# A change to a kernel

A Trainium2 kernel in raw Bass. Each change is traced through the code before it is run; then its result is given, and at the end why.

## The inputs

The reference program's inputs, by name, type and shape:

~~~text
L0_attn_x: float32 [16, 256, 128]
L0_attn_A_log: float32 [128, 16]
L0_attn_D_param: float32 [128]
L0_attn_W_bc: float32 [128, 32]
L0_attn_W_dt: float32 [128, 64]
L0_attn_W_dtproj: float32 [64, 128]
L0_attn_b_dtproj: float32 [128]
L0_ffn_gate_w: float32 [8, 128]
L0_ffn_w1: float32 [8, 128, 512]
L0_ffn_b1: float32 [8, 512]
L0_ffn_w2: float32 [8, 512, 128]
L0_ffn_b2: float32 [8, 128]
L1_attn_W_Q: float32 [128, 128]
L1_attn_W_K: float32 [128, 128]
L1_attn_W_V: float32 [128, 128]
L1_ffn_gamma: float32 [128]
L1_ffn_beta: float32 [128]
L1_ffn_Wg: float32 [8, 128]
L1_ffn_bg: float32 [8]
L1_ffn_W1: float32 [8, 512, 128]
L1_ffn_b1: float32 [8, 512]
L1_ffn_W2: float32 [8, 128, 512]
L1_ffn_b2: float32 [8, 128]
~~~

## The kernel

This version passes the check below. Parts that the changes do not touch are left out, as marked.

~~~python
from contextlib import ExitStack
import concourse.bass as bass
from concourse import mybir
ALU = mybir.AluOpType
ACT = mybir.ActivationFunctionType
AX_X = mybir.AxisListType.X
F32, F16, BF16 = mybir.dt.float32, mybir.dt.float16, mybir.dt.bfloat16
I32, U32 = mybir.dt.int32, mybir.dt.uint32
P = 128
SEQ, SLEN, D = 16, 256, 128
NTOK = SEQ * SLEN
TILES = NTOK // P
GROUPS = 8
TG = TILES // GROUPS
GC = TG * P
NS = 16
RANK = 64
NE = 8
HID = 512
HC = HID // P
HEADS, HD = 16, 8
LN_EPS = 1e-5
TOP_EPS = (1e-9, 1e-8)
BLOCKS = 72
TICKS = ((0, 7, 10, 11, 11, 11, 11, 11), (9,) * GROUPS)
LATE = 6
# ... lines 27 to 39 left out
XIN = 4
XR = 8
RR = 4
AHEAD = 4
PAIRS = 2 * TILES
# ... lines 45 to 47 left out
assert BLOCKS >= 2 * TILES + NE - 1 and all(sum(t) == BLOCKS for t in TICKS) and BLOCKS % XR == 0 and XR % 2 == 0 and BLOCKS % RR == 0
CLOSE = sum(TICKS[0][:-1]) + NS
class Steps:
    def __init__(self, eng, sem):
        self.eng, self.sem, self.n = eng, sem, 0
# ... lines 53 to 55 left out
    def wait(self):
        self.eng.wait_ge(self.sem, self.n)
    def seq(self, ins):
        self.done(ins)
        self.wait()
def build(nc, a, out):
    ctx = ExitStack()
    with ctx:
        def sb(name, shape, dt=F32):
            return ctx.enter_context(nc.sbuf_tensor(name, shape, dt))
        def ps(name, shape, dt=F32):
            return ctx.enter_context(nc.psum_tensor(name, shape, dt))
        def sem(name):
            return ctx.enter_context(nc.semaphore(name))
# ... lines 70 to 75 left out
        x = sb("x", [P, TILES, D])
        xT = sb("xT", [P, NTOK])
        big = sb("big", [P, NTOK])
        parts = sb("parts", [P, NTOK], BF16)
        decay = sb("decay", [P, NS, GC])
        c_ring = sb("c_ring", [P, 2, GC])
        work = sb("work", [P, 8, GC])
# ... lines 83 to 87 left out
        b1_parts = sb("b1_parts", [P, P], F16)
# ... lines 89 to 92 left out
        arena = sb("arena", [P, 9 * HID // 2])
        res = sb("res", [P, RR, D])
        b1 = sb("b1", [P, 2 * 2 * NE * HC])
        idf = sb("idf", [P, P])
        idh = sb("idh", [P, P], F16)
# ... lines 98 to 107 stand in the diff
        wqkv = sb("wqkv", [P, 3 * D])
        gb = sb("gb", [P, 2, D])
        cols = sb("cols", [P, 2 + NS])
        avec = sb("avec", [P, NS])
        bgate = sb("bgate", [P, NE])
        stats = sb("stats", [P, TILES, 6])
        mean = sb("mean", [P, TILES])
        vare = sb("vare", [P, TILES])
        rstd = sb("rstd", [P, TILES])
        ntmp = sb("ntmp", [P, TILES])
        more = sb("more", [P, TILES])
        logits = sb("logits", [P, TILES, NE])
        mask = sb("mask", [P, TILES * NE], BF16)
        count = sb("count", [P, P])
        count_h = sb("count_h", [P, P], BF16)
        row_f = sb("row_f", [P, 1])
        topw = sb("topw", [P, 2, TILES])
        pair_of = sb("pair_of", [P, BLOCKS], I32)
        row_of = sb("row_of", [P, BLOCKS], I32)
        eid = sb("eid", [1, BLOCKS], I32)
        pb = ps("pb", [P, 4, GC])
        ph = ps("ph", [P, 2, HID])
# ... lines 130 to 136 stand in the diff
        s_stage = [sem(f"s_stage{i}") for i in range(8)]
        s_rout = [sem(f"s_rout{i}") for i in range(2)]
        s_rhi, s_rlo = sem("s_rhi"), sem("s_rlo")
        s_zero = sem("s_zero")
        s_low1, s_high1, s_inv, s_idx = sem("s_low1"), sem("s_high1"), sem("s_inv"), sem("s_idx")
# ... lines 142 to 147 left out
        s_dve = sem("s_dve")
        s_const = sem("s_const")
        s_aexp = sem("s_aexp")
        s_avec = sem("s_avec")
        s_whi, s_wlo = sem("s_whi"), sem("s_wlo")
        s_var, s_rstd = sem("s_var"), sem("s_rstd")
        s_xn = sem("s_xn")
        s_xnT = sem("s_xnT")
# ... lines 156 to 162 stand in the diff
        s_delta = sem("s_delta")
        s_mask, s_rank = sem("s_mask"), sem("s_rank")
        s_expin, s_expout = sem("s_expin"), sem("s_expout")
        s_topw = sem("s_topw")
        s_slot = sem("s_slot")
        s_lows = sem("s_lows")
        s_bb = sem("s_bb")
        s_cT = sem("s_cT")
# ... lines 171 to 195 left out
        count_i, row_i = arena[:, 0:P].bitcast(I32), arena[:, P:P + 1].bitcast(I32)
        at_f = mask[:, :].bitcast(F32).rearrange("p (k q) -> p k q", k=2)
        var2, rstd2, tmp2 = (stats[:, :, :].rearrange("p t c -> p (t c)")[:, i * TILES:(i + 1) * TILES] for i in range(3))
        empty = stats[:, :, :].rearrange("p t c -> p (t c)")[:, 0:BLOCKS]
        hid_f = arena[:, 0:FR * HID].rearrange("p (r c) -> p r c", r=FR)
        hid = arena[:, 0:2 * HID].rearrange("p (r c) -> p r c", r=2)
# ... lines 202 to 204 left out
        tmp_a, tmp_b = (arena[:, 2 * HID + k * GC:2 * HID + (k + 1) * GC] for k in range(2))
        yT = work[:, 7, :]
        q_of, v_of = (work[:, 0, :], work[:, 7, :]), (work[:, 2, :], work[:, 6, :])
        work_all = work[:, :, :].rearrange("p a c -> p (a c)")
        xn = work_all.rearrange("p (t c) -> p t c", c=D)
# ... lines 210 to 220 stand in the diff
            return bass.ds(g * GC + t * P, P)
        def col(i):
            return bass.ds(i, 1)
        def ticks_of(l, g):
            return range(sum(TICKS[l][:g]), sum(TICKS[l][:g + 1]))
        def inverted_at(c):
            return 3 + 2 * c
        def po_of(l, b):
            return pb[:, 3, 0:D] if l == 1 and b % 2 else po[:, 0:D]
        def turned(par):
            return ph[:, 0, :] if par else py
        def logs(g):
            return tmp_b if g % 2 else tmp_a
        def results(l, i):
            return big[:, i * GC:(i + 1) * GC] if l else decay[:, i, :]
        def highs(e, c):
            for i in range(CHUNK):
                q = c * CHUNK + i
                ins = e.tensor_scalar(high_one[:, c % 2, i, :], count_h[:, 0:BLOCKS], at_f[:, 1, q:q + 1],
# ... lines 240 to 254 left out
        def tick_at(g, n):
            if g == GROUPS - 1:
                return CLOSE - NS + n
            first = LATE if g == 1 else 0
            here = ticks_of(0, g)
            for i, tick in enumerate(here):
                if n == first + (2 * i + 1) * (NS - first) // (2 * len(here)):
# ... lines 262 to 269 left out
            return of
        @block.sync
        def _(e):
            part = TILES // XIN
            for i in range(XIN):
# ... lines 275 to 285 stand in the diff
                      for k in range(2) for l in range(2)]
            small += [(gbc[:, 0:1], a["gamma"].rearrange("o d -> d o")), (gbc[:, 1:2], a["beta"].rearrange("o d -> d o"))]
            assert len(small) == SMALL
            for dst, src in small:
                e.dma_start(dst, src).then_inc(s_small, 16)
# ... lines 291 to 303 left out
            for dst, src in ((wqkv[:, :], a["wqkv"]), (gb[:, 0, :], a["gamma"].to_broadcast([P, D])),
                             (gb[:, 1, :], a["beta"].to_broadcast([P, D]))):
                e.dma_start(dst, src).then_inc(s_late, 16)
            for l in range(2):
                for g in range(GROUPS):
                    e.wait_ge(s_rlo, l * GROUPS + g + 1)
                    e.dma_start(rows_dram[l][g * GC:(g + 1) * GC, :].rearrange("(t p) c -> p t c", p=P),
                                rows[:, g % 2, :, :]).then_inc(s_rout[g % 2], 16)
                    if l == 0:
                        e.wait_ge(s_cT, g + 1)
                        e.dma_start(c_dram[:, group(g)], c_stage[112:128, g % 2, :]).then_inc(s_cst[g % 2], 16)
# ... lines 315 to 317 left out
                if l == 0:
# ... lines 319 to 322 left out
                    for g in range(GROUPS):
                        for n in range(NS):
# ... lines 325 to 329 left out
                            e.dma_start(c_row(at), c_dram[n:n + 1, group(g)].to_broadcast([P, GC]))\
# ... lines 331 to 335 left out
                for turn_ in range(0, GROUPS // BACK):
                    for q in range(BACK):
                        g = turn_ * BACK + q
                        e.wait_ge(s_x1, g + (1 + l * GROUPS))
                        for k in range(2):
                            e.dma_start(results(l, 2 * q + k).rearrange("p (t c) -> p t c", t=TG),
                                        res_dram[l][bass.ds(g * GC + k * NTOK, GC), :].rearrange(
                                            "(t p) c -> p t c", p=P)).then_inc(s_back[q], 16)
        @block.gpsimd
        def _(e):
            st = Steps(e, s_pool)
            e.memset(ones[:, :], 1.0)
            e.memset(idf[:, :], 0.0)
            e.memset(idh[:, :], 0.0)
            e.memset(upper[:, :], 1.0)
            e.memset(pick[:, :], 0.0)
            e.memset(chosen[:, :], 0.0)
            e.memset(b2_parts[:, :], 0.0)
            e.iota(count_i, pattern=[[1, P]], base=0, channel_multiplier=0)
            st.seq(e.iota(row_i, pattern=[[0, 1]], base=0, channel_multiplier=1))
            e.affine_select(out=idf[:, :], in_=idf[:, :], compare_op=ALU.not_equal, fill=1.0, base=0,
                            pattern=[[-1, P]], channel_multiplier=1)
            e.affine_select(out=idh[:, :], in_=idh[:, :], compare_op=ALU.not_equal, fill=1.0, base=0,
# ... lines 359 to 367 stand in the diff
            e.memset(eid[:, :], 0).then_inc(s_const, 1)
            e.wait_ge(s_small, 16 * SMALL)
            e.tensor_copy(b2_parts[0:2 * NE, :], b2_raw[0:2 * NE, :])
            st.seq(e.tensor_copy(b2_parts[64:64 + 2 * NE, :], b2_raw[64:64 + 2 * NE, :]))
            e.tensor_tensor(b2_parts[64:64 + 2 * NE, :], b2_raw[64:64 + 2 * NE, :], b2_parts[64:64 + 2 * NE, :],
                            ALU.subtract).then_inc(s_b2p, 1)
            e.wait_ge(s_b2p, 1)
            def rows_low(l, g):
                e.wait_ge(s_rhi, l * GROUPS + g + 1)
                hi, lo = (rows[:, g % 2, :, k * D:(k + 1) * D] for k in range(2))
                e.tensor_tensor(lo, (xf if l else xn)[:, g * TG:(g + 1) * TG, :], hi, ALU.subtract).then_inc(s_rlo, 1)
            for i in range(2 * NE):
# ... lines 380 to 382 left out
                sl = slice(i * HID, (i + 1) * HID)
                e.tensor_tensor(w1l[:, sl], stage[:, i % 8, 0:HID], w1h[:, sl], ALU.subtract).then_inc(s_wlo, 1)
            e.wait_ge(s_wlo, 2 * NE)
            e.memset(starts, 0.0).then_inc(s_zero, 1)
            for l in range(2):
# ... lines 388 to 405 left out
                def send(b):
                    e.wait_ge(s_res, l * BLOCKS + b + 1)
                    e.indirect_dma_start(res_dram[l], bass.IndirectOffsetOnAxis(pair_of[:, b:b + 1], 0),
                                         res[:, b % RR, :], None, bounds_check=NRES - 1,
# ... lines 410 to 430 left out
                    for b in range(AHEAD):
                        fetch(b)
                for tick in range(BLOCKS + DRAIN) if l else range(CLOSE, BLOCKS + DRAIN):
                    blocks_tick(tick)
        @block.scalar
# ... lines 436 to 446 stand in the diff
                e.wait_ge(s_back[q], g // BACK * 32 + (32 + l * (32 * GROUPS // BACK)))
                for t in range(TG):
                    at = results(l, 2 * q + 1)[:, t * D:(t + 1) * D]
                    ins = e.activation(at, at, ACT.Identity, scale=topw[:, 1, col(g * TG + t)])
                ins.then_inc(s_scl, 1)
# ... lines 452 to 476 stand in the diff
                        st.done(e.activation(logs(k), logs(k), ACT.Exp, scale=-1.0))
                    st.wait()
                    for k in (g - 1, g):
                        e.activation(logs(k), logs(k), ACT.Ln, bias=1.0).then_inc(s_soft, 1)
            def weights_high(i):
                e.wait_ge(s_stage[i % 8], 32 if i >= NE else 16)
                sl = slice(i * HID, (i + 1) * HID)
                e.copy(w1h[:, sl], stage[:, i % 8, 0:HID]).then_inc(s_whi, 1)
            def rows_high(l, g):
                if l == 0:
                    e.wait_ge(s_xn, g + 1)
                else:
                    e.wait_ge(s_gb, g + 1)
# ... lines 490 to 507 stand in the diff
            def decay_of(g, n):
                e.wait_ge(s_scan, g * NS + (n + 1))
                inner = [v.rearrange("p (s t) -> p s t", t=SLEN)[:, :, 1:SLEN] for v in (decay[:, n, :], big[:, group(g)])]
                e.activation(inner[0], inner[1], ACT.Exp, scale=avec[:, n:n + 1]).then_inc(s_a, 1)
            def block_in(l, b):
                pair = (l * BLOCKS + b) // 2
                e.wait_ge(s_xr, pair + 1)
                if pair >= 2:
                    e.wait_ge(s_l1, 2 * pair - 2)
                e.copy(xrT[:, pair % 2, :], px[:, 0:4 * D]).then_inc(s_xrout, 1)
            def block_gelu(l, b):
# ... lines 519 to 522 left out
                e.activation(hid_f[:, b % FR, :], ph[:, b % 2, :], ACT.Gelu).then_inc(s_gelu, 1)
            def block_out(l, b):
# ... lines 525 to 527 left out
                e.copy(res[:, b % RR, :], po_of(l, b)).then_inc(s_res, 1)
# ... lines 529 to 535 left out
            def lows(c):
# ... lines 537 to 539 left out
                for i in range(CHUNK):
                    q = c * CHUNK + i
                    ins = e.activation(low_one[:, c % 2, i, :], count_h[:, :], ACT.Abs, scale=-1.0,
                                       bias=at_f[:, 0, q:q + 1])
                st.seq(ins)
                one = low_one[:, c % 2, :, :].rearrange("p i c -> p (i c)")
                e.activation(one, one, ACT.Relu, scale=-1.0, bias=1.0).then_inc(s_lows, 1)
# ... lines 547 to 565 left out
            e.wait_ge(s_avec, 1)
            lows(0)
            for n in range(NS):
                decay_of(0, n)
            due = []
            for g in range(GROUPS):
                scan_group(g, due)
            e.wait_ge(s_const, 1)
# ... lines 574 to 580 stand in the diff
                                       bias=ntmp[:, col(g * TG + t)], scale=rstd[:, col(g * TG + t)])
                ins.then_inc(s_xn, 1)
# ... lines 583 to 589 stand in the diff
                    g = pair * 2 + par
                    e.wait_ge(s_xnT, g + (GROUPS + 1))
                    e.copy(xT[:, group(g)], turned(par)).then_inc(s_xT, 1)
                    normalise(g + 2)
            for g in range(GROUPS - 2, GROUPS):
                e.wait_ge(s_xnT, g + (GROUPS + 1))
                e.copy(xT[:, group(g)], turned(g % 2)).then_inc(s_xT, 1)
            def add_normalised(g):
                for t in range(TG):
                    ins = e.activation(x_all[:, tile(g, t)], x_all[:, tile(g, t)], ACT.Identity,
                                       bias=ntmp[:, col(g * TG + t)], scale=more[:, col(g * TG + t)])
# ... lines 601 to 605 left out
            def v_out(g):
# ... lines 607 to 609 left out
                e.copy(v_of[g % 2].rearrange("p (t c h) -> p t c h", t=TG, c=HD),
                       pb[:, 2, :].rearrange("p (t h c) -> p t c h", t=TG, c=HD)).then_inc(s_v, 1)
            def head_exps(g):
                for k, at in enumerate((q_of[g % 2], work[:, 1, :])):
                    e.wait_ge(s_qks, g * 2 + (k + 2))
                    e.activation(at, at, ACT.Exp).then_inc(s_qke, 1)
# ... lines 616 to 630 left out
            for g in range(GROUPS + 2):
                if g < GROUPS:
                    weight(1, g)
                if g >= 2:
                    e.wait_ge(s_x1, g - 2 + (GROUPS + BACK + 1))
                    e.dma_start(out[bass.ds((g - 2) * GC, GC), :].rearrange("(t p) d -> p t d", p=P),
                                x[:, bass.ds((g - 2) * TG, TG), :]).then_inc(s_out, 16)
            e.wait_ge(s_out, 16 * GROUPS)
        @block.tensor
# ... lines 640 to 646 stand in the diff
                ins.then_inc(s_xnT, 1)
            def gate_logits(l, g, src):
                for t in range(TG):
                    at = (g * TG + t) * NE
                    ins = e.matmul(po[:, at:at + NE], src[:, tile(g, t)], gate1[:, :] if l else gate[:, 0, :],
                                   start=True, stop=True)
                ins.then_inc(s_lg, 1)
            def ranks(l):
                e.wait_ge(s_mask, l + 1)
# ... lines 656 to 687 stand in the diff
                if at >= 3:
                    e.wait_ge(s_scan, NS + at - 2)
                spread(g, n, at % 3, s_bb, 0)
            def y_sum(g, n):
                at = g * NS + n
# ... lines 693 to 699 left out
                e.matmul(py, idf[:, :], product_row(g * NS + n), start=(n == 0), stop=(n == NS - 1))\
# ... lines 701 to 711 left out
            def block_up(l, b, expert):
# ... lines 713 to 718 left out
                e.matmul(ph[:, b % 2, :].rearrange("p (c t) -> p c t", c=HC), b1_parts[:, :],
                         chosen[:, bass.ds(en * HC + l * NE * HC, HC)].unsqueeze(2).to_broadcast([P, HC, P]),
                         start=True, stop=False)
                for c in range(HC):
                    w = bass.ds(en * HID + (l * NE * HID + c * P), P)
                    o = ph[:, b % 2, c * P:(c + 1) * P]
# ... lines 725 to 728 left out
            def block_down(l, b, expert):
# ... lines 730 to 735 left out
                e.matmul(o, chosen[:, bass.ds(en + l * NE, 1)].to_broadcast([P, P]), b2_parts[:, :],
# ... lines 737 to 756 left out
            def to_tokens(g):
                e.wait_ge(s_yT, g + 1)
                for t in range(TG):
                    ins = e.transpose(py[:, t * P:(t + 1) * P], yT[:, t * P:(t + 1) * P], idf[:, :])
                ins.then_inc(s_yTT, 1)
            def scan_group(g, expert):
                for n in range(NS):
# ... lines 764 to 770 left out
                    if n == LATE and g == 1:
                        e.wait_ge(s_b1p, 1)
# ... lines 773 to 795 left out
            for g in range(GROUPS):
# ... lines 797 to 800 left out
                if g > 0:
                    e.wait_ge(s_xT, g + GROUPS)
                    gate_logits(1, g - 1, xT)
            e.wait_ge(s_xT, 2 * GROUPS)
            gate_logits(1, GROUPS - 1, xT)
            e.wait_ge(s_late, 48)
            def head_products(g):
# ... lines 808 to 810 left out
                for t in range(TG):
                    for k in range(3):
                        ins = e.matmul(pb[:, k, t * D:(t + 1) * D], xT[:, tile(g, t)], wqkv[:, k * D:(k + 1) * D],
# ... lines 814 to 831 left out
        def _(e):
            st = Steps(e, s_dve)
            e.sem_inc(s_scan, NS)
            e.sem_inc(s_x1, BACK)
            for free in (s_delta, s_att, s_qks, s_tran):
                e.sem_inc(free, 1)
            def stats_of(src, g):
                for t in range(TG):
# ... lines 840 to 861 stand in the diff
                                          mean[:, col(g * TG + t)],
                                          rstd[:, col(g * TG + t)], ALU.subtract, ALU.mult)
                return ins
            def lows(l, c):
                if c >= 2:
# ... lines 867 to 869 left out
                for i in range(CHUNK if l else 0):
                    q = c * CHUNK + i
                    e.tensor_scalar(low_one[:, c % 2, i, :], count_h[:, :], at_f[:, 0, q:q + 1], None,
# ... lines 873 to 877 left out
                e.tensor_scalar(high_row[:, c % 2, :, :].rearrange("p i c -> p (i c)"),
                                high_one[:, c % 2, :, :].rearrange("p i c -> p (i c)"), 0.0, row_f[:, 0:1],
                                ALU.is_gt, ALU.mult).then_inc(s_low1, 1)
            def rows_at(l):
# ... lines 882 to 884 left out
                st.seq(e.scalar_tensor_tensor(out=pair_of[:, :], in0=v, scalar=float(-P), in1=empty,
                                              op0=ALU.add, op1=ALU.add))
                e.tensor_scalar(row_of[:, :], pair_of[:, :], NTOK - 1, None, ALU.bitwise_and).then_inc(s_idx, 1)
            def route(l):
                full, scratch = [P, TILES, NE], [0]
# ... lines 890 to 892 left out
                def tk(v):
                    return v.rearrange("p (t k) -> p t k", t=TILES)
                top, topi = tk(place(256)), tk(place(256).bitcast(U32))
                two, first, second, spare = tk(place(64)), tk(place(256)), tk(place(256)), tk(place(256))
                totals, upto, dest = tk(place(256)), tk(place(256)), tk(place(256))
                over, per, ends, base = (place(n) for n in (NE * TILES, NE, NE, NE))
# ... lines 899 to 902 left out
                sums, second_e = place(TILES), place(TILES)
                for t in range(TILES):
                    ins = e.max(top[:, t, :], logits[:, t, :])
                st.seq(ins)
                for t in range(TILES):
# ... lines 908 to 910 left out
                number = count[:, 0:NE].unsqueeze(1).to_broadcast(full)
                e.tensor_tensor(first, number, two[:, :, 0:1].to_broadcast(full), ALU.is_equal)
                st.seq(e.tensor_tensor(second, number, two[:, :, 1:2].to_broadcast(full), ALU.is_equal))
                e.tensor_tensor(tk(mask[:, :]), first, second, ALU.add).then_inc(s_mask, 1)
                e.tensor_tensor(logits[:, :, :], logits[:, :, :], top[:, :, 0:1].to_broadcast(full),
                                ALU.subtract).then_inc(s_expin, 1)
                e.wait_ge(s_rank, l + 1)
                rank, tot = tk(py[:, 0:TILES * NE]), tk(py[:, TILES * NE:2 * TILES * NE])
                st.seq(e.tensor_copy(totals, tot))
                for n in range(NE):
                    ins = e.tensor_tensor_scan(upto[:, :, n], ones[:, 0:TILES], totals[:, :, n], 0.0, ALU.mult, ALU.add)
                st.seq(ins)
                st.seq(e.tensor_scalar(base, upto[:, TILES - 1, :], 1.0 / P, None, ALU.mult))
                over3 = over.rearrange("p (k j) -> p k j", k=NE)
                st.seq(e.tensor_tensor(over3, base.unsqueeze(2).to_broadcast([P, NE, TILES]),
                                       count[:, 0:TILES].unsqueeze(1).to_broadcast([P, NE, TILES]), ALU.is_gt))
                st.seq(e.tensor_reduce(per, over3, AX_X, ALU.add))
                st.seq(e.tensor_tensor_scan(ends, ones[:, 0:NE], per, 0.0, ALU.mult, ALU.add))
                st.seq(e.tensor_tensor(base, ends, per, ALU.subtract))
                st.seq(e.tensor_scalar(base, base, float(P), None, ALU.mult))
                st.seq(e.tensor_tensor(dest, rank, upto, ALU.add))
                st.seq(e.tensor_tensor(dest, dest, totals, ALU.subtract))
                st.seq(e.tensor_tensor(dest, dest, base.unsqueeze(1).to_broadcast(full), ALU.add))
                for k, chosen in enumerate((first, second)):
                    st.seq(e.tensor_tensor(spare, chosen, dest, ALU.mult))
                    st.seq(e.tensor_reduce(slotf[:, k, :], spare, AX_X, ALU.add))
# ... lines 937 to 941 left out
                st.seq(e.tensor_tensor(hits3, count[0:1, 0:BLOCKS].unsqueeze(2).to_broadcast([1, BLOCKS, NE]),
                                       ends[0:1, :].unsqueeze(1).to_broadcast([1, BLOCKS, NE]), ALU.is_ge))
                st.seq(e.tensor_reduce(hit[0:1, :], hits3, AX_X, ALU.add))
# ... lines 945 to 948 left out
                e.tensor_reduce(sums, logits[:, :, :], AX_X, ALU.add)
                st.seq(e.tensor_tensor(spare, second, logits[:, :, :], ALU.mult))
                st.seq(e.tensor_reduce(second_e, spare, AX_X, ALU.add))
                st.seq(e.scalar_tensor_tensor(out=sums, in0=sums, scalar=TOP_EPS[l], in1=second_e,
                                              op0=ALU.mult, op1=ALU.add))
                st.seq(e.tensor_scalar(sums, sums, 1.0, None, ALU.add))
                st.seq(e.reciprocal(topw[:, 0, :], sums))
                e.tensor_tensor(topw[:, 1, :], topw[:, 0, :], second_e, ALU.mult).then_inc(s_topw, 1)
                e.wait_ge(s_topw, l + 1)
            def combine(l, turn_, q):
                g = turn_ * BACK + q
                e.wait_ge(s_back[q], turn_ * 32 + (32 + l * (32 * GROUPS // BACK)))
                for t in range(TG):
                    at = x_all[:, tile(g, t)]
                    ins = e.scalar_tensor_tensor(out=at, in0=results(l, 2 * q)[:, t * D:(t + 1) * D],
                                                 scalar=topw[:, 0, col(g * TG + t)], in1=at,
                                                 op0=ALU.mult, op1=ALU.add)
                st.seq(ins)
                e.wait_ge(s_scl, l * GROUPS + g + 1)
# ... lines 968 to 998 stand in the diff
                e.tensor_tensor(big[:, group(g)], big[:, group(g)], log, ALU.add).then_inc(s_delta, 1)
                st.seq(e.engine_nop())
# ... lines 1001 to 1010 stand in the diff
                g = pair * 2
                normalise(work_all, x_all, g + 2).then_inc(s_xn, 1)
                scan_input(g + 1)
                above_zero(g + 1)
                normalise(work_all, x_all, g + 3).then_inc(s_xn, 1)
                scan_input(g + 2)
# ... lines 1017 to 1026 stand in the diff
            route(0)
            def block_out(l, b):
                at = l * BLOCKS + b
                e.wait_ge(s_l2, at + 1)
                if at >= RR:
                    e.wait_ge(s_sent[b % RR], 16 * (at // RR))
                e.tensor_copy(res[:, b % RR, :], po[:, 0:D]).then_inc(s_res, 1)
# ... lines 1034 to 1037 left out
            def drive(g, n):
                at = g * NS + n
                e.wait_ge(s_bb, at + 1)
                e.tensor_tensor(pb[:, at % 3, :], dx, pb[:, at % 3, :], ALU.mult).then_inc(s_bx, 1)
            def scan(g, n):
# ... lines 1043 to 1049 left out
                e.tensor_tensor_scan(product_row(at), decay[:, n, :], pb[:, at % 3, :],
                                     0.0, ALU.mult, ALU.add).then_inc(s_scan, 1)
# ... lines 1052 to 1057 left out
            def join(at):
                e.wait_ge(s_prod, single(at - 1))
                e.wait_ge(s_second, pairs(at))
                e.tensor_tensor(product_row(at - 1), product_row(at - 1), product_row(at), ALU.add).then_inc(s_pair, 1)
            def begin_scan(g):
                st.seq(e.tensor_tensor(dx, big[:, group(g)], xT[:, group(g)], ALU.mult))
                drive(g, 0)
            def skip_in(g):
                e.wait_ge(s_ysum, single(g * NS + NS - 1))
                e.scalar_tensor_tensor(out=yT, in0=xT[:, group(g)], scalar=cols[:, 1:2], in1=py,
                                       op0=ALU.mult, op1=ALU.add).then_inc(s_yT, 1)
            def end_scan(g):
                e.wait_ge(s_yTT, g + 1)
                e.tensor_tensor(x_all[:, group(g)], x_all[:, group(g)], py, ALU.add).then_inc(s_att, 1)
# ... lines 1072 to 1103 left out
            begin_scan(0)
            for g in range(GROUPS):
                scan_group(g)
            for turn_ in range(0, GROUPS // BACK):
                for q in range(BACK):
# ... lines 1109 to 1115 stand in the diff
            st.seq(e.tensor_tensor(tmp2, rstd[:, :], rstd[:, :], ALU.mult))
# ... lines 1117 to 1123 stand in the diff
            st.seq(e.tensor_scalar(tmp2, tmp2, -0.5, 1.5, ALU.mult, ALU.add))
            st.seq(e.tensor_tensor(rstd2, rstd2, tmp2, ALU.mult))
            e.wait_ge(s_late, 48)
            def scaled(g):
                e.wait_ge(s_xn, g + (GROUPS + 1))
                for t in range(TG):
                    at, i = tile(g, t), g * TG + t
                    ins = e.scalar_tensor_tensor(out=big[:, at], in0=work_all[:, at], scalar=rstd2[:, i:i + 1],
                                                 in1=gb[:, 0, :], op0=ALU.mult, op1=ALU.mult)
                ins.then_inc(s_xf, 1)
            def shifted(g):
                e.wait_ge(s_xf, g + 1)
                v = big[:, group(g)].rearrange("p (t c) -> p t c", t=TG)
                e.tensor_tensor(v, v, gb[:, 1, :].unsqueeze(1).to_broadcast([P, TG, D]), ALU.add).then_inc(s_gb, 1)
# ... lines 1138 to 1143 left out
            st.seq(e.tensor_tensor(logits[:, :, :], po[:, 0:TILES * NE].rearrange("p (t k) -> p t k", t=TILES),
                                   rstd2.unsqueeze(2).to_broadcast([P, TILES, NE]), ALU.mult))
            st.seq(e.tensor_tensor(logits[:, :, :], logits[:, :, :],
                                   bgate[:, :].unsqueeze(1).to_broadcast([P, TILES, NE]), ALU.add))
# ... lines 1148 to 1154 left out
            def head_shift(g):
                psq = pb[:, 0, :].rearrange("p (c d) -> p c d", d=HD)
                psk = pb[:, 1, :].rearrange("p (t h d) -> p t d h", t=TG, d=HD)
# ... lines 1158 to 1160 left out
                e.tensor_tensor(q_of[g % 2].rearrange("p (c d) -> p c d", d=HD), psq,
                                qmax.unsqueeze(2).to_broadcast([P, TG * HEADS, HD]), ALU.subtract).then_inc(s_qks, 1)
                e.tensor_tensor(k_.rearrange("p (t d h) -> p t d h", t=TG, d=HD), psk,
                                kmax.rearrange("p (t d) -> p t d", t=TG).unsqueeze(3).to_broadcast(
                                    [P, TG, HD, HEADS]), ALU.subtract).then_inc(s_qks, 1)
            def head_state(g):
                e.wait_ge(s_qke, g * 2 + 2)
                e.wait_ge(s_v, g + 2)
                e.tensor_reduce(qsum, q_of[g % 2].rearrange("p (c d) -> p c d", d=HD), AX_X, ALU.add)
                st.seq(e.tensor_reduce(ksum, k_.rearrange("p (c h) -> p c h", h=HEADS), AX_X, ALU.add))
                e.reciprocal(qsum, qsum)
                st.seq(e.reciprocal(ksum, ksum))
                for t in range(TG):
                    heads_last = product[:, 0, t, :].rearrange("p (d c h) -> p d c h", d=HD, c=HD)
                    kt = k_[:, t * D:(t + 1) * D].rearrange("p (d h) -> p d h", d=HD).unsqueeze(2).to_broadcast(last)
                    vt = v_of[g % 2][:, t * D:(t + 1) * D].rearrange("p (c h) -> p c h", c=HD).unsqueeze(1)\
                        .to_broadcast(last)
                    st.seq(e.tensor_tensor(heads_last, kt, vt, ALU.mult))
                    st.done(e.tensor_reduce(raw[:, t * HD * HD:(t + 1) * HD * HD].rearrange("p (d c) -> p d c", c=HD),
                                            heads_last, AX_X, ALU.add))
                st.wait()
                e.tensor_tensor(t_[:, 0:TG * HD * HD].rearrange("p (t c d) -> p t d c", t=TG, d=HD),
                                raw.rearrange("p (t d c) -> p t d c", t=TG, d=HD),
                                ksum.rearrange("p (t d) -> p t d", t=TG).unsqueeze(3).to_broadcast(
                                    [P, TG, HD, HD]), ALU.mult).then_inc(s_tran, 1)
                e.wait_ge(s_tran, g + 2)
            def head_out(g):
                for t in range(TG):
                    qt = q_of[g % 2][:, t * D:(t + 1) * D].rearrange("p (h d) -> p h d", d=HD).unsqueeze(2)\
                        .to_broadcast(full)
                    tt = t_[:, t * HD * HD:(t + 1) * HD * HD].rearrange("p (c d) -> p c d", d=HD)\
                        .unsqueeze(1).to_broadcast(full)
                    st.seq(e.tensor_tensor(product[:, 1, t, :].rearrange("p (h c d) -> p h c d", d=HD, c=HD),
                                           qt, tt, ALU.mult))
                    st.done(e.tensor_reduce(o_[:, t * D:(t + 1) * D],
                                            product[:, 1, t, :].rearrange("p (c d) -> p c d", d=HD), AX_X, ALU.add))
                st.wait()
                o3 = o_.rearrange("p (c d) -> p c d", d=HD)
                st.seq(e.tensor_tensor(o3, o3, qsum.unsqueeze(2).to_broadcast([P, TG * HEADS, HD]), ALU.mult))
                e.tensor_tensor(x_all[:, group(g)], x_all[:, group(g)], o_, ALU.add).then_inc(s_att, 1)
# ... lines 1201 to 1210 left out
def kernel(**inputs):
# ... lines 1212 to 1218 left out
    arrays = {
        "x": v[L0 + "x"].reshape(NTOK, D), "A_log": v[L0 + "A_log"], "D_param": v[L0 + "D_param"].reshape(D, 1),
        "W_bc": v[L0 + "W_bc"], "W_dt": v[L0 + "W_dt"], "W_dtproj": v[L0 + "W_dtproj"],
        "b_dt": v[L0 + "b_dtproj"].reshape(D, 1), "gate_0": v["L0_ffn_gate_w"].T, "gate_1": v["L1_ffn_Wg"].T,
# ... lines 1223 to 1227 left out
        "bg": v["L1_ffn_bg"].reshape(1, NE), "w1_1": v["L1_ffn_W1"].transpose(0, 2, 1),
# ... lines 1229 to 1239 left out
~~~

## The check

Each version is built for the chip and then run in the instruction-level simulator with its race detector on. The run must end, and the outputs must be finite and agree with the reference within bounds. A version can fail by a data race, a semaphore race, a deadlock, NaN or inf, wrong values, a read of memory that it has not written, or a refusal by the build. The simulator fills memory that was never written with NaN and refuses most reads of bytes that still belong to an earlier tile.

## Change 1, to the kernel above

~~~diff
--- before.py
+++ after.py
@@ -98,10 +98,12 @@
         table = sb("table", [1, 1])
         upper = sb("upper", [P, P], BF16)
         ones = sb("ones", [P, P], BF16)
-        pick = sb("pick", [96, 2 * NS], BF16)
+        pick = sb("pick", [P, 2 * NS], BF16)
         wbc = sb("wbc", [P, P])
         wdt = sb("wdt", [P, RANK])
         wdp = sb("wdp", [RANK, D])
+        wdtT = sb("wdtT", [RANK, D])
+        wdelta = sb("wdelta", [P, D])
         gate = sb("gate", [P, 2, NE])
         gate1 = sb("gate1", [P, NE])
         gbc = sb("gbc", [P, 2])
@@ -130,7 +132,8 @@
         px = ps("px", [P, 2 * GC], F16)
         po = ps("po", [P, GC])
         s_x = [sem(f"s_xin{i}") for i in range(XIN)]
-        s_small = sem("s_small")
+        s_small, s_first = sem("s_small"), sem("s_first")
+        s_wt, s_wtc, s_wc, s_wcc = sem("s_wt"), sem("s_wtc"), sem("s_wc"), sem("s_wcc")
         s_late = sem("s_late")
         s_b1T, s_b1h, s_b1p, s_b2p = sem("s_b1T"), sem("s_b1h"), sem("s_b1p"), sem("s_b2p")
         s_w2 = sem("s_w2")
@@ -156,7 +159,6 @@
         s_xT = sem("s_xT")
         s_lg = sem("s_lg")
         s_bc, s_parts = sem("s_bc"), sem("s_parts")
-        s_low, s_lowout = sem("s_low"), sem("s_lowout")
         s_pre = sem("s_pre")
         s_abs, s_relu = sem("s_abs"), sem("s_relu")
         s_soft = sem("s_soft")
@@ -210,11 +212,12 @@
         x_all = x[:, :, :].rearrange("p t c -> p (t c)")
         xf = big[:, :].rearrange("p (t c) -> p t c", t=TILES)
         logits_all = logits[:, :, :].rearrange("p t k -> p (t k)")
-        low = res[:, :, :].rearrange("p r c -> p (r c)")[0:RANK, 0:GC]
         product = decay_all.rearrange("p (k t c) -> p k t c", k=2, t=TG)
         py = pb[:, 3, :]
         c_stage = xrow[:, :, :].rearrange("p r c -> p (r c)").bitcast(F32).rearrange("p (k c) -> p k c", k=2)
-        SMALL = 22
+        SMALL = 12
+        FIRST = 10
+        PART = TILES // XIN
         def group(g):
             return bass.ds(g * GC, GC)
         def tile(g, t):
@@ -275,11 +278,7 @@
                 e.dma_start(x[:, i * part:(i + 1) * part, :],
                             a["x"][i * part * P:(i + 1) * part * P, :].rearrange("(t p) d -> p t d", p=P))\
                     .then_inc(s_x[i], 16)
-            small = [(wbc[:, 32 * q:32 * q + 32], a["W_bc"]) for q in range(4)]
-            small += [(wdt[:, :], a["W_dt"]), (wdp[:, :], a["W_dtproj"]), (gate[:, 0, :], a["gate_0"]),
-                      (gate[:, 1, :], a["gate_1"]), (cols[:, 0:1], a["b_dt"]),
-                      (cols[:, 1:2], a["D_param"]), (cols[:, 2:2 + NS], a["A_log"]),
-                                            (bgate[:, :], a["bg"].to_broadcast([P, NE]))]
+            small = [(gate[:, 1, :], a["gate_1"]), (bgate[:, :], a["bg"].to_broadcast([P, NE]))]
             small += [(b1[:, (2 * k + l) * NE * HC:(2 * k + l + 1) * NE * HC], a[f"b1_{l}"])
                       for k in range(2) for l in range(2)]
             small += [(b2_raw[64 * k + l * NE:64 * k + (l + 1) * NE, :], a[f"b2_{l}"].rearrange("o (n d) -> (o n) d", n=NE))
@@ -359,9 +358,9 @@
                             pattern=[[-1, P]], channel_multiplier=1)
             e.affine_select(out=upper[:, :], in_=upper[:, :], compare_op=ALU.is_gt, fill=0.0, base=0,
                             pattern=[[1, P]], channel_multiplier=-1)
-            for q in range(3):
+            for first in (0, 64, 96):
                 st.seq(e.affine_select(out=pick[:, :], in_=pick[:, :], compare_op=ALU.not_equal, fill=1.0,
-                                       base=-32 * q, pattern=[[-1, 2 * NS]], channel_multiplier=1))
+                                       base=-first, pattern=[[-1, 2 * NS]], channel_multiplier=1))
             for k in range(2):
                 st.seq(e.affine_select(out=chosen[:, :], in_=chosen[:, :], compare_op=ALU.not_equal, fill=1.0,
                                        base=-64 * k, pattern=[[-1, 2 * NE * HC]], channel_multiplier=1))
@@ -436,11 +435,16 @@
         def _(e):
             st = Steps(e, s_act)
             e.sem_inc(s_v, 1)
-            e.wait_ge(s_small, 16 * SMALL)
-            e.activation(avec[:, :], cols[:, 2:2 + NS], ACT.Exp).then_inc(s_aexp, 1)
-            def rstd_of(n):
+            first = [(wdt[:, :], a["W_dt"]), (wdp[:, :], a["W_dtproj"])]
+            first += [(wbc[:, 32 * q:32 * q + 32], a["W_bc"]) for q in range(4)]
+            first += [(gate[:, 0, :], a["gate_0"]), (cols[:, 0:1], a["b_dt"]), (cols[:, 1:2], a["D_param"]),
+                      (cols[:, 2:2 + NS], a["A_log"])]
+            assert len(first) == FIRST
+            for dst, src in first:
+                e.dma_start(dst, src).then_inc(s_first, 16)
+            def rstd_of(n, tiles):
                 e.wait_ge(s_var, n)
-                e.activation(rstd[:, :], vare[:, :], ACT.Sqrt).then_inc(s_rstd, 1)
+                e.activation(rstd[:, tiles], vare[:, tiles], ACT.Sqrt).then_inc(s_rstd, 1)
             def weight(l, g):
                 q = g % BACK
                 e.wait_ge(s_topw, l + 1)
@@ -452,25 +456,24 @@
             def gate_exp(n):
                 e.wait_ge(s_expin, n)
                 e.activation(logits_all, logits_all, ACT.Exp).then_inc(s_expout, 1)
-            rstd_of(1)
+            rstd_of(1, slice(0, PART))
+            e.wait_ge(s_wt, 1)
+            e.copy(wdtT[:, :], pb[0:RANK, 2, 0:P]).then_inc(s_wtc, 1)
+            e.wait_ge(s_wc, 1)
+            e.copy(wdelta[:, :], pb[:, 2, 2 * P:3 * P]).then_inc(s_wcc, 1)
             def channels_out(g):
                 e.wait_ge(s_xnT, g + 1)
                 e.copy(xT[:, group(g)], py).then_inc(s_xT, 1)
-            def low_out(g):
-                e.wait_ge(s_low, g + 1)
-                if g > 0:
-                    e.wait_ge(s_pre, g)
-                e.copy(low, pb[0:RANK, 2, :]).then_inc(s_lowout, 1)
             def c_out(g):
                 e.wait_ge(s_bc, g + 1)
                 if g >= 2:
                     e.wait_ge(s_cst[g % 2], 16 * (g // 2))
-                e.copy(c_stage[96:128, g % 2, :], pb[96:128, 1, :]).then_inc(s_cT, 1)
+                e.copy(c_stage[96:128, g % 2, :], pb[96:128, 1 + g % 2, :]).then_inc(s_cT, 1)
             def softplus(g):
                 e.wait_ge(s_pre, g + 1)
                 if g >= 2:
                     e.wait_ge(s_delta, g)
-                e.activation(logs(g), ph[:, 0, :], ACT.Abs, bias=cols[:, 0:1]).then_inc(s_abs, 1)
+                e.activation(logs(g), ph[:, g % 2, :], ACT.Abs, bias=cols[:, 0:1]).then_inc(s_abs, 1)
                 if g % 2:
                     e.wait_ge(s_abs, g + 1)
                     for k in (g - 1, g):
@@ -490,18 +493,20 @@
                 if g >= 2:
                     e.wait_ge(s_rout[g % 2], 16 * (g // 2 + l * GROUPS // 2))
                 e.copy(rows[:, g % 2, :, 0:D], (xf if l else xn)[:, g * TG:(g + 1) * TG, :]).then_inc(s_rhi, 1)
-            e.wait_ge(s_b1T, 1)
-            e.copy(b1_parts[:, :], pb[:, 0, 0:P]).then_inc(s_b1h, 1)
             channels_out(0)
+            rstd_of(2, slice(PART, TILES))
             for g in range(GROUPS):
+                if g == 2:
+                    e.wait_ge(s_b1T, 1)
+                    e.copy(b1_parts[:, :], pb[:, 0, 0:P]).then_inc(s_b1h, 1)
                 rows_high(0, g)
-                low_out(g)
                 c_out(g)
                 weights_high(2 * g)
                 if g + 1 < GROUPS:
                     channels_out(g + 1)
                 softplus(g)
                 weights_high(2 * g + 1)
+            e.activation(avec[:, :], cols[:, 2:2 + NS], ACT.Exp).then_inc(s_aexp, 1)
             gate_exp(1)
             def table_for(function):
                 st.seq(e.activation(table[:, :], avec[0:1, 0:1], function))
@@ -574,7 +579,7 @@
             st.seq(e.activation(table[:, :], idf[0:1, 0:1], ACT.Sqrt))
             for g in range(GROUPS):
                 weight(0, g)
-            rstd_of(2)
+            rstd_of(3, slice(0, TILES))
             def normalise(g):
                 for t in range(TG):
                     ins = e.activation(work_all[:, tile(g, t)], x_all[:, tile(g, t)], ACT.Identity,
@@ -583,7 +588,7 @@
             e.wait_ge(s_norm, 1)
             normalise(0)
             normalise(1)
-            e.wait_ge(s_var, 3)
+            e.wait_ge(s_var, 4)
             e.activation(rstd2, var2, ACT.Sqrt).then_inc(s_rstd, 1)
             for pair in range(0, GROUPS // 2 - 1):
                 for par in range(2):
@@ -640,7 +645,7 @@
         def _(e):
             e.sem_inc(s_qkv, 1)
             e.wait_ge(s_const, 1)
-            e.wait_ge(s_small, 16 * SMALL)
+            e.wait_ge(s_first, 16 * FIRST)
             def to_channels(src, g, dst=py):
                 for t in range(TG):
                     ins = e.transpose(dst[:, t * P:(t + 1) * P], src[:, tile(g, t)], idf[:, :])
@@ -656,32 +661,33 @@
                 e.matmul(py[:, 0:TILES * NE], upper[:, :], mask[:, :], start=True, stop=True)
                 e.matmul(py[:, TILES * NE:2 * TILES * NE], ones[:, :], mask[:, :], start=True, stop=True)\
                     .then_inc(s_rank, 1)
-            e.transpose(pb[:, 0, 0:P], b1[:, :], idf[:, :])
-            e.matmul(pb[:, 0, P:P + NE], gbc[:, 1:2].to_broadcast([P, P]), gate[:, 1, :], start=True, stop=True)\
-                .then_inc(s_b1T, 1)
+            e.transpose(pb[0:RANK, 2, 0:P], wdt[:, :], idf[:, :]).then_inc(s_wt, 1)
+            e.wait_ge(s_wtc, 1)
+            e.matmul(pb[:, 2, 2 * P:3 * P], wdtT[:, :], wdp[:, :], start=True, stop=True).then_inc(s_wc, 1)
             e.wait_ge(s_xn, 1)
             to_channels(work_all, 0)
+            e.wait_ge(s_wcc, 1)
             for g in range(GROUPS):
+                if g == 2:
+                    e.wait_ge(s_small, 16 * SMALL)
+                    e.transpose(pb[:, 0, 0:P], b1[:, :], idf[:, :])
+                    e.matmul(pb[:, 0, P:P + NE], gbc[:, 1:2].to_broadcast([P, P]), gate[:, 1, :], start=True, stop=True)\
+                        .then_inc(s_b1T, 1)
                 e.wait_ge(s_xT, g + 1)
-                if g > 0:
-                    e.wait_ge(s_lowout, g)
-                e.matmul(pb[0:RANK, 2, :], wdt[:, :], xT[:, group(g)], start=True, stop=True).then_inc(s_low, 1)
-                if g > 0:
-                    e.wait_ge(s_parts, g)
-                    e.wait_ge(s_cT, g)
-                e.matmul(pb[:, 1, :], wbc[:, :], xT[:, group(g)], start=True, stop=True).then_inc(s_bc, 1)
+                if g >= 2:
+                    e.wait_ge(s_relu, g - 1)
+                    e.wait_ge(s_parts, g - 1)
+                    e.wait_ge(s_cT, g - 1)
+                e.matmul(ph[:, g % 2, :], wdelta[:, :], xT[:, group(g)], start=True, stop=True).then_inc(s_pre, 1)
+                e.matmul(pb[:, 1 + g % 2, :], wbc[:, :], xT[:, group(g)], start=True, stop=True).then_inc(s_bc, 1)
                 gate_logits(0, g, xT)
                 if g + 1 < GROUPS:
                     e.wait_ge(s_xn, g + 2)
                     to_channels(work_all, g + 1)
-                e.wait_ge(s_lowout, g + 1)
-                if g > 0:
-                    e.wait_ge(s_relu, g)
-                e.matmul(ph[:, 0, :], wdp[:, :], low, start=True, stop=True).then_inc(s_pre, 1)
             ranks(0)
             e.wait_ge(s_slot, 1)
             def spread(g, n, bank, ready, c):
-                e.matmul(pb[:, bank, :], pick[:, c + n:c + n + 1].to_broadcast([96, P]), parts[0:96, group(g)],
+                e.matmul(pb[:, bank, :], pick[:, c + n:c + n + 1].to_broadcast([P, P]), parts[:, group(g)],
                          start=True, stop=True).then_inc(ready, 1)
             def b_row(g, n):
                 at = g * NS + n
@@ -840,22 +846,22 @@
                     ins = e.bn_stats(stats[:, bass.ds(g * TG + t, 1), :].rearrange("p a c -> p (a c)"),
                                      src[:, tile(g, t)])
                 return ins
-            def moments(n):
-                m_even, q_even, m_odd, q_odd = (stats[:, :, i] for i in (1, 2, 4, 5))
-                e.tensor_tensor(mean[:, :], m_even, m_odd, ALU.add)
-                st.seq(e.tensor_tensor(ntmp[:, :], m_even, m_odd, ALU.subtract))
-                st.seq(e.tensor_tensor(ntmp[:, :], ntmp[:, :], ntmp[:, :], ALU.mult))
-                st.seq(e.tensor_tensor(vare[:, :], q_even, q_odd, ALU.add))
-                e.tensor_scalar(mean[:, :], mean[:, :], 0.5, None, ALU.mult)
-                st.seq(e.tensor_scalar(vare[:, :], vare[:, :], 1.0 / D, LN_EPS, ALU.mult, ALU.add))
-                e.scalar_tensor_tensor(out=vare[:, :], in0=ntmp[:, :], scalar=0.25, in1=vare[:, :],
-                                       op0=ALU.mult, op1=ALU.add).then_inc(s_var, 1)
+            def moments(n, tiles):
+                m_even, q_even, m_odd, q_odd = (stats[:, tiles, i] for i in (1, 2, 4, 5))
+                m, v, r, tmp = (s[:, tiles] for s in (mean, vare, rstd, ntmp))
+                e.tensor_tensor(m, m_even, m_odd, ALU.add)
+                st.seq(e.tensor_tensor(tmp, m_even, m_odd, ALU.subtract))
+                st.seq(e.tensor_tensor(tmp, tmp, tmp, ALU.mult))
+                st.seq(e.tensor_tensor(v, q_even, q_odd, ALU.add))
+                e.tensor_scalar(m, m, 0.5, None, ALU.mult)
+                st.seq(e.tensor_scalar(v, v, 1.0 / D, LN_EPS, ALU.mult, ALU.add))
+                e.scalar_tensor_tensor(out=v, in0=tmp, scalar=0.25, in1=v, op0=ALU.mult, op1=ALU.add).then_inc(s_var, 1)
                 e.wait_ge(s_rstd, n)
-                st.seq(e.reciprocal(rstd[:, :], rstd[:, :]))
-                st.seq(e.tensor_tensor(ntmp[:, :], rstd[:, :], rstd[:, :], ALU.mult))
-                st.seq(e.tensor_tensor(ntmp[:, :], ntmp[:, :], vare[:, :], ALU.mult))
-                st.seq(e.tensor_scalar(ntmp[:, :], ntmp[:, :], -0.5, 1.5, ALU.mult, ALU.add))
-                st.seq(e.tensor_tensor(rstd[:, :], rstd[:, :], ntmp[:, :], ALU.mult))
+                st.seq(e.reciprocal(r, r))
+                st.seq(e.tensor_tensor(tmp, r, r, ALU.mult))
+                st.seq(e.tensor_tensor(tmp, tmp, v, ALU.mult))
+                st.seq(e.tensor_scalar(tmp, tmp, -0.5, 1.5, ALU.mult, ALU.add))
+                st.seq(e.tensor_tensor(r, r, tmp, ALU.mult))
             def normalise(dst, src, g):
                 for t in range(TG):
                     ins = e.tensor_scalar(dst[:, tile(g, t)], src[:, tile(g, t)],
@@ -968,31 +974,24 @@
                 e.tensor_tensor(x_all[:, group(g)], x_all[:, group(g)], results(l, 2 * q + 1), ALU.add)\
                     .then_inc(s_x1, 1)
                 e.wait_ge(s_x1, g + (BACK + 1 + l * GROUPS))
-            for i in range(XIN):
+            def arrived(i):
                 e.wait_ge(s_x[i], 16)
                 for g in range(i * GROUPS // XIN, (i + 1) * GROUPS // XIN):
                     st.done(stats_of(x_all, g))
+            arrived(0)
             st.wait()
-            moments(1)
-            e.wait_ge(s_const, 1)
-            e.tensor_copy(row_f[:, :], row_i)
-            e.tensor_copy(count_h[:, :], count_i)
-            st.seq(e.tensor_copy(count[:, :], count_i))
-            e.wait_ge(s_aexp, 1)
-            e.tensor_scalar(avec[:, :], avec[:, :], -1.0, None, ALU.mult).then_inc(s_avec, 1)
+            moments(1, slice(0, PART))
             def scan_input(g):
                 e.wait_ge(s_bc, g + 1)
-                pg, left = parts[0:96, group(g)], hid[0:96, 0, :]
-                st.seq(e.tensor_copy(pg, pb[0:96, 1, :]))
-                e.tensor_tensor(left, pb[0:96, 1, :], pg, ALU.subtract).then_inc(s_parts, 1)
+                src, left = pb[:, 1 + g % 2, :], hid[:, 0, :]
+                st.seq(e.tensor_copy(parts[:, group(g)], src))
+                e.tensor_tensor(left[64:128, :], src[64:128, :], parts[64:128, group(g)], ALU.subtract).then_inc(s_parts, 1)
                 e.wait_ge(s_parts, g + 1)
-                e.tensor_copy(parts[32:64, group(g)], hid[32:64, 0, :])
-                st.seq(e.tensor_copy(parts[64:96, group(g)], hid[64:96, 0, :]))
-                st.seq(e.tensor_tensor(hid[64:96, 0, :], hid[64:96, 0, :], parts[64:96, group(g)], ALU.subtract))
-                st.seq(e.tensor_copy(parts[64:96, group(g)], hid[64:96, 0, :]))
+                st.seq(e.tensor_copy(parts[64:128, group(g)], left[64:128, :]))
+                st.seq(e.tensor_tensor(parts[96:128, group(g)], left[96:128, :], parts[96:128, group(g)], ALU.subtract))
             def above_zero(g):
                 e.wait_ge(s_abs, g + 1)
-                e.tensor_scalar(big[:, group(g)], ph[:, 0, :], cols[:, 0:1], 0.0, ALU.add, ALU.max).then_inc(s_relu, 1)
+                e.tensor_scalar(big[:, group(g)], ph[:, g % 2, :], cols[:, 0:1], 0.0, ALU.add, ALU.max).then_inc(s_relu, 1)
             def soft(g, log):
                 e.wait_ge(s_soft, g + 1)
                 e.wait_ge(s_relu, g + 1)
@@ -1001,10 +1000,14 @@
             AHEAD = 2
             for g in range(AHEAD):
                 normalise(work_all, x_all, g).then_inc(s_xn, 1)
-            e.wait_ge(s_b1h, 1)
-            e.tensor_tensor(b1_parts[64:128, :], pb[64:128, 0, 0:P], b1_parts[64:128, :], ALU.subtract)
-            e.tensor_tensor(bgate[:, :], bgate[:, :], pb[:, 0, P:P + NE], ALU.add)
-            e.tensor_scalar(gate1[:, :], gate[:, 1, :], gbc[:, 0:1], None, ALU.mult).then_inc(s_b1p, 1)
+            for i in range(1, XIN):
+                arrived(i)
+            st.wait()
+            e.wait_ge(s_const, 1)
+            e.tensor_copy(row_f[:, :], row_i)
+            e.tensor_copy(count_h[:, :], count_i)
+            st.seq(e.tensor_copy(count[:, :], count_i))
+            moments(2, slice(PART, TILES))
             scan_input(0)
             above_zero(0)
             for pair in range(0, GROUPS // 2 - 1):
@@ -1017,10 +1020,17 @@
                 for k in range(2):
                     soft(g + k, logs(k))
                 above_zero(g + 2)
+                if pair == 0:
+                    e.wait_ge(s_b1h, 1)
+                    e.tensor_tensor(b1_parts[64:128, :], pb[64:128, 0, 0:P], b1_parts[64:128, :], ALU.subtract)
+                    e.tensor_tensor(bgate[:, :], bgate[:, :], pb[:, 0, P:P + NE], ALU.add)
+                    e.tensor_scalar(gate1[:, :], gate[:, 1, :], gbc[:, 0:1], None, ALU.mult).then_inc(s_b1p, 1)
             scan_input(GROUPS - 1)
             above_zero(GROUPS - 1)
             for g in (GROUPS - 2, GROUPS - 1):
                 soft(g, logs(g))
+            e.wait_ge(s_aexp, 1)
+            e.tensor_scalar(avec[:, :], avec[:, :], -1.0, None, ALU.mult).then_inc(s_avec, 1)
             e.wait_ge(s_rlo, GROUPS)
             e.wait_ge(s_lg, GROUPS)
             st.seq(e.tensor_copy(logits_all, po[:, 0:TILES * NE]))
@@ -1109,7 +1119,7 @@
                     combine(0, turn_, q)
                     st.done(stats_of(x_all, turn_ * BACK + q))
             st.wait()
-            moments(2)
+            moments(3, slice(0, TILES))
             e.tensor_scalar(more[:, :], rstd[:, :], 1.0, None, ALU.add)
             e.scalar_tensor_tensor(out=ntmp[:, :], in0=mean[:, :], scalar=-1.0, in1=rstd[:, :],
                                    op0=ALU.mult, op1=ALU.mult).then_inc(s_norm, 1)
@@ -1117,7 +1127,7 @@
             st.seq(e.scalar_tensor_tensor(out=tmp2, in0=vare[:, :], scalar=-LN_EPS, in1=tmp2,
                                           op0=ALU.add, op1=ALU.mult))
             e.tensor_scalar(var2, tmp2, LN_EPS, None, ALU.add).then_inc(s_var, 1)
-            e.wait_ge(s_rstd, 3)
+            e.wait_ge(s_rstd, 4)
             st.seq(e.reciprocal(rstd2, rstd2))
             st.seq(e.tensor_tensor(tmp2, rstd2, rstd2, ALU.mult))
             st.seq(e.tensor_tensor(tmp2, tmp2, var2, ALU.mult))
~~~

### Trace

1. The diff in order.
 - Buffers: `pick` grows to [P,32]; `wdtT` [64,128] and `wdelta` [128,128] are new.
 - Semaphores: `s_first`, `s_wt`, `s_wtc`, `s_wc`, `s_wcc` are new; `s_low`, `s_lowout` and the alias `low` are gone.
 - `SMALL` 22 to 12, `FIRST` 10, `PART` 8. Sync's small list shrinks.
 - Pool: `pick` diagonals move to 0, 64, 96.
 - ACT: issues ten DMAs; `rstd_of` gains a tile slice; two weight copies are added; `low_out` is gone; `c_out` reads bank 1+g%2; softplus reads `ph[:, g%2]`; the b1 copy moves to g==2; the `avec` Exp moves after the loop.
 - PE: forms `wdelta` in bank 2, moves the b1 transpose to g==2, and alternates `ph` banks and `pb` banks 1/2; `spread` contracts over 128 rows.
 - DVE: split moments, a new `scan_input`, moved const copies, b1 correction and `avec` negation; later `s_var`/`s_rstd` targets rise by one.

2. DMA counts. Small: 2 + 4 (b1) + 4 (b2) + 2 (gamma, beta) = 12. First: 2 + 4 + 1 + 2 + 1 = 10. Both match. PE waits `s_first` at 160 before reading `wdt`, `wdp`, `wbc` or `gate[:,0]`. ACT's `cols` bias is read behind `s_pre`, which PE raises after that wait; DVE's read sits behind `s_abs`. `gbc`, `gate[:,1]` and `bgate` on DVE are read behind `s_b1h`, which follows `s_b1T`, which follows PE's `s_small` wait at 192. Covered.

3. Weight product. `e.transpose(pb[0:RANK, 2, 0:P], wdt[:, :], idf[:, :])` gives [64,128]; ACT copies it after `s_wt` and raises `s_wtc`. PE then multiplies wdtT.T @ wdp into [128, 256:384] of bank 2, ACT copies after `s_wc`, and PE waits `s_wcc` before `wdelta` is used. The product is W_dt·W_dtproj, so wdelta.T @ xT is the old two-step value. Bank 2 is next written at g=1, behind `s_wcc`. No stale read here.

4. Does the split of the moments starve anything? TILES=32, so `PART`=8 tiles, groups 0 and 1, exactly `AHEAD = 2`. `s_var` goes 1, 2, then 3 with var2 giving 4; `s_rstd` goes 1, 2, 3, 4. The waits are `rstd_of(1)`, `rstd_of(2)`, `rstd_of(3)`, `s_var` 4 and `s_rstd` 4. They agree. ACT reaches `rstd_of(2)` after `channels_out(0)`, which needs `s_xnT` 1, which needs only `s_xn` 1 from DVE; DVE raises that before it waits for `s_rstd` 2. No cycle.

5. Run of the first trips. PE g=0 writes ph0 and bank 1, then transposes group 1 (`s_xn` 2, available). g=1 writes ph1 and bank 2, then needs `s_xn` 3. DVE gives it after `scan_input(0)` (`s_bc` 1) and `above_zero(0)` (`s_abs` 1); ACT gives `s_abs` 1 after `channels_out(1)`. At g=2 PE waits `s_small`, writes bank 0, then needs `s_xT` 3 and `s_relu` 1, `s_parts` 1, `s_cT` 1, all from group 0. ACT at g==2 waits `s_b1T`, already on its way. DVE's `s_b1h` wait comes after `above_zero(2)`, and ACT raised it before `softplus(2)`. At g=7 the waits are 6, 6, 6, from group 5, the last user of that parity. Progress is unbroken.

6. Is ph overwritten early? `s_relu >= g-1` means `above_zero(g-2)` ended, and that one waited for `s_abs` g-1, so the Abs read is over too. Bank 1+g%2 has `s_parts` and `s_cT` for its two readers against PE's next write. PE against readers is closed.

7. `pick` and `parts` values. The select fills where p - first - j = 0, so rows 0..31, 64..95 and 96..127 carry ones and rows 32..63 zeros. `parts` rows 0..63 hold the high part. Rows 64..127 become bf16 of `left`; rows 96..127 then become `left` minus that middle part. With four copies of W_bc, high + middle + low is summed, and rows 32..63 are finite and multiplied by zero. All 128 rows of `parts` are written by `tensor_copy(parts[:, group(g)], src)`. The values are right.

8. `hid` overlaps `count_i` and `row_i` in the arena. Both are copied before `scan_input(0)`, with `st.seq` on the last copy, so `left` comes later.

9. Now the two readers against each other. ACT:
`e.wait_ge(s_bc, g + 1)` ... `e.copy(c_stage[96:128, g % 2, :], pb[96:128, 1 + g % 2, :])`.
DVE:
`e.wait_ge(s_bc, g + 1)`; `src = pb[:, 1 + g % 2, :]`; `st.seq(e.tensor_copy(parts[:, group(g)], src))`, then the subtract reads `src[64:128, :]`.
Before the change DVE read `pb[0:96, 1, :]`, quadrants 0 to 2, while ACT read 96:128, quadrant 3: disjoint quadrants of one bank. Now DVE covers partitions 0..127 and also reads quadrant 3. The Trainium skill's PSUM page says two different engines on one bank × 32-partition quadrant at once raise `PSUM_COLLISION`, ScalarE-read with VectorE-read included, and return wrong data.

10. Does another semaphore order them? For g=0, ACT runs `rstd_of(2)`, `rows_high(0,0)`, `c_out(0)`. DVE before `scan_input(0)` waits for `s_rstd` 2, which is raised before `c_out(0)`, so it does not cover it. DVE waits for no `s_cT`, and ACT's `c_out` waits for no `s_parts`; only PE takes those. For g=1, DVE waits for `s_abs` 1 in `above_zero(0)` before `scan_input(1)`, but ACT issues `c_out(1)` after `softplus(0)`, so again nothing. For g=3, `above_zero(2)` waits `s_abs` 3, raised in `softplus(2)`, before `c_out(3)`. The pair is unordered at every group. By contrast `above_zero` waits `s_abs` and the b1 correction waits `s_b1h`, so those same-bank readers are ordered.

11. The remaining places. b1 at bank 0: ACT reads, then DVE behind `s_b1h`; the next bank 0 write is `spread`, behind `s_slot`. `avec`: Exp, `s_aexp`, negation, `s_avec` before the decays; ACT's `table_for` reads after `gate_exp(1)`, whose `s_expin` DVE raises later than the negation. `to_broadcast([P, P])` against `parts[:, group(g)]` matches at K=128. Net SBUF growth is about 1 KiB; the full sum has hidden terms.

12. Weighing: no deadlock, stale read or value error appears. What remains is an unordered ACT read and DVE read of quadrant 3 of bank 1+g%2, open from g=0. The doubt is only whether the detector counts two reads as a bank conflict; the silicon does. The expected failure is a PSUM bank conflict at the first `c_out`/`scan_input` pair.

Verdict before the run: it fails with a data race (chance of passing: 13 in 100).

### Result

The version failed with a data race.

~~~text
PsumBankConflict: PSUM bank conflict (core 0): DVE READ(pb) and the earlier Activation READ(pb) both use PSUM bank 1, partitions 96-127, and nothing orders them: the earlier instruction is Activation instruction #17 and engine DVE is only synchronized with Activation instructions through #15.
Prior Instruction I-2127 : ACT TensorCopy wait:S[s_bc]>=1 out=[dt.float32@xrow_set+98304:[[1024, 32], [1, 512]]] in=[dt.float32@pb_set+197120:[[2048, 32], [1, 512]]]  update:S[s_cT]++1
Current Instruction I-18800 : DVE TensorCopy wait:S[s_bc]>=1 out=[dt.bfloat16@parts_set:[[4096, 128], [1, 512]]] in=[dt.float32@pb_set+512:[[2048, 128], [1, 512]]]  update:S[s_dve]++1
~~~

## Trying a fix

Steps 9 and 10 found this fault: Activation #17 is `c_out(0)` and the DVE copy is `scan_input(0)`, meeting in bank 1, partitions 96-127, while DVE knows Activation only through #15. A repair can make DVE wait for that group's `s_cT`; waiting there keeps the 128-row copy.

~~~diff
--- before.py
+++ after.py
@@ -984,4 +984,5 @@
             def scan_input(g):
                 e.wait_ge(s_bc, g + 1)
+                e.wait_ge(s_cT, g + 1)
                 src, left = pb[:, 1 + g % 2, :], hid[:, 0, :]
                 st.seq(e.tensor_copy(parts[:, group(g)], src))
~~~

`s_cT` rises on the ACT read itself, so both DVE reads follow it in every group; PE's wait for `s_parts` orders them before the bank's next use. The new risk is a cycle: `c_out(g)` stands behind `softplus(g-1)`, whose `s_delta` target g-1 comes from `soft(g-3)`, issued before `scan_input(g)`, and behind `s_xn` g+1, also raised earlier. None closes. Left-out waits or a hidden second fault remain the main doubt. Chance of passing: 85 in 100.

The patched version passed the check.

The patched version passed, so the pair is ordered and the wait closes no cycle; it was not run on a chip. The patch cures the fault: `s_cT` rises on ACT's read itself. It gives up the overlap of that read with DVE's copy, quadrants 0 to 2 included. The forecast's `s_parts` wait on PE reaches only groups 0 to 5; after groups 6 and 7 the banks' next use follows `e.wait_ge(s_slot, 1)`.

## Why change 1 failed

The deciding rule, on the PSUM page of the Trainium skill, is that two engines may not use one bank and quadrant unordered, reads included. In the original kernel DVE read `pb[0:96, 1, :]`, so quadrant 3 belonged to ACT alone and the pair needed no wait. A chip would be harmed if the two overlap: error 1004 and wrong read data.

The trace in hindsight. The trace's forecast was right. Step 9 decided it by comparing the partitions of the two readers before and after the change, and step 10 by looking for a wait that orders them, with groups 0, 1 and 3 as cases. Step 10's words "only PE takes those" are false: Sync also waits for `s_cT`, and DVE waits for its own `s_parts` inside `scan_input`. Neither wait orders ACT's read against DVE's copy, so the step's conclusion stands. The result settles the doubt left in step 12: the checker does count two reads as a bank conflict. The failing run stopped at group 0 and did not reach the later groups. The sound values claimed in step 7 and the absence of deadlock in steps 4 and 5 were not tested by it; the patched version, which ran to its end within bounds, agrees with both.

To carry over. When a change widens one engine's PSUM access to more partitions, list the other engines that read or write the same bank and find a wait between them for each quadrant now shared; a common wait on the producing matmul does not order the two readers.
